# A change to a kernel

A Trainium2 kernel in Tile for eight cores. Each change is traced through the code before it is run; then its result is given, and at the end why.

## The inputs

From the reference program:

~~~python
kernel_name = 'mk_adaln_d2_jaxref_r4_4881b5'
~~~

The reference program's inputs, by name, type and shape, before any split over the cores:

~~~text
L0_attn_query: bfloat16 [4, 1024, 256]
L0_attn_Wq: bfloat16 [256, 256]
L0_attn_bq: bfloat16 [256]
L0_attn_Wk: bfloat16 [256, 256]
L0_attn_bk: bfloat16 [256]
L0_attn_Wv: bfloat16 [256, 256]
L0_attn_bv: bfloat16 [256]
L0_attn_Wo: bfloat16 [256, 256]
L0_attn_bo: bfloat16 [256]
L0_attn_conv_w: bfloat16 [16, 16, 3]
L0_attn_conv_b: bfloat16 [16]
L0_ffn_W_fc: bfloat16 [1024, 256]
L0_ffn_W_proj: bfloat16 [256, 1024]
L0_c: bfloat16 [4, 256]
L0_wmod: bfloat16 [256, 1536]
L1_attn_Wq: bfloat16 [256, 256]
L1_attn_bq: bfloat16 [256]
L1_attn_Wk: bfloat16 [256, 256]
L1_attn_bk: bfloat16 [256]
L1_attn_Wv: bfloat16 [256, 256]
L1_attn_bv: bfloat16 [256]
L1_attn_Wu: bfloat16 [256, 256]
L1_attn_bu: bfloat16 [256]
L1_attn_Wo: bfloat16 [256, 256]
L1_attn_bo: bfloat16 [256]
L1_attn_scale: bfloat16 [256]
L1_ffn_Wg: bfloat16 [256, 8]
L1_ffn_W1: bfloat16 [8, 256, 512]
L1_ffn_W2: bfloat16 [8, 256, 512]
L1_ffn_W3: bfloat16 [8, 512, 256]
L1_c: bfloat16 [4, 256]
L1_wmod: bfloat16 [256, 1536]
~~~

## The kernel

This version passes the check below. Parts that the changes do not touch are left out, as marked.

~~~python
import numpy as np
from concourse import mybir
import concourse.bass as bass
from concourse.masks import make_identity
F32 = mybir.dt.float32
F16 = mybir.dt.float16
BF = mybir.dt.bfloat16
FR = mybir.dt.float32r
A = mybir.ActivationFunctionType
O = mybir.AluOpType
AX = mybir.AxisListType.X
THETA = None
def _spike_count(y):
    mem, s = 0.0, 0
    for _ in range(5):
        r = 1.0 if mem > 1.0 else 0.0
        mem = 0.9 * mem + y - r
        s += mem > 1.0
    return s
def _thresholds():
    th = []
    for j in range(1, 6):
        lo, hi = 0.0, 4.0
        for _ in range(80):
            mid = 0.5 * (lo + hi)
            if _spike_count(mid) >= j:
                hi = mid
            else:
                lo = mid
        th.append(lo)
    return th
def input_shard_spec():
    b = ("core_a", "core_b")
    return {
        "L0_attn_query": (b, None, None),
        "L0_c": (b, None),
        "L1_c": (b, None),
        "L0_attn_conv_w": ("hbm", None, None),
    }
# ... lines 40 to 43 left out
    pid = nc.partition_id()
    hf = pid % 2
# ... lines 46 to 55 left out
def _body(tc, nc, ins, out, pid, hf, flag_dram, cp, mp, wp):
    pe, act, dve, pool, sp = nc.tensor, nc.scalar, nc.vector, nc.gpsimd, nc.sync
    x_in = ins["L0_attn_query"]
    orecv = cp.tile([128, 8, 448], BF, name="orecv")
    srecv = cp.tile([128, 8, 256], BF, name="srecv")
    yrecv = [cp.tile([128, 8, 512], BF, name="yrecv%d" % i) for i in range(2)]
    orecv7 = cp.tile([128, 8, 64], BF, name="orecv7")
# ... lines 63 to 65 left out
    s0 = scm.__enter__()
    def load(name, shape, src, eng=sp, dtype=BF, pool_=cp):
        t = pool_.tile(shape, dtype, name=name)
        eng.dma_start(out=t[:], in_=src)
        return t
    def stash(dst, src, eng=sp):
        eng.dma_start(out=dst, in_=src)
        return dst
    def part(t, lo_, a):
        return lambda f: t[:].rearrange("p r f -> p (r f)")[:, lo_ : lo_ + a * f].rearrange("p (a f) -> p a f", a=a)
    c0 = load("c0", [128, 2], ins["L0_c"][0].rearrange("(a p) -> p a", p=128))
    xt = s0.tile([128, 8, 256], BF, name="xt")
    def load_x(n):
        sp.dma_start(out=xt[:, 4 * n : 4 * n + 4, :].rearrange("p (g z) e -> p g (z e)", z=2),
                     in_=x_in[0, n * 512 : n * 512 + 512, :].rearrange("(g p z) e -> p g (z e)", p=128, z=2))
# ... lines 81 to 87 left out
    flg = cp.tile([128, 4], F32, name="flg")
# ... lines 89 to 91 left out
    wv = s0.tile([128, 2, 256], BF, name="wv")
    bv0 = cp.tile([128, 2], BF, name="bv0")
    for i in range(2):
        rows = bass.ds(hf * 128 if i == 0 else 128 - hf * 128, 128)
# ... lines 96 to 99 left out
    xo = mp.tile([128, 4, 256], BF, name="xo")
    sp.dma_start(out=xo[:], in_=x_in[0, bass.ds(hf * 512, 512), :].rearrange("(j p) e -> p j e", p=128))
    wo = cp.tile([128, 2, 256], BF, name="wo")
# ... lines 103 to 106 left out
    bvu1 = cp.tile([1, 512], BF, name="bvu1")
# ... lines 108 to 110 left out
    mw1 = cp.tile([128, 8, 2, 512], BF, name="mw1")
    mw2 = cp.tile([128, 8, 2, 512], BF, name="mw2")
# ... lines 113 to 116 left out
    QT = kp.tile([128, 2, 1024], FR, name="QT")
    Kp = kp.tile([128, 2, 1026], F32, name="Kp")
    V = kp.tile([128, 8, 8, 17], F16, name="V")
    xT = s0.tile([128, 2, 1024], BF, name="xT")
    rbc = s0.tile([128, 1024], F32, name="rbc")
    wt = cp.tile([128, 2, 24], F32, name="wt")
    wfcT = cp.tile([128, 2, 1024], BF, name="wfcT")
    wpjT = cp.tile([128, 8, 256], BF, name="wpjT")
    woTg = cp.tile([128, 2, 256], F16, name="woTg")
    l1T = {n: cp.tile([128, 2, 256], BF, name="l1T" + n) for n in ("Wq", "Wk")}
    l1vuT = cp.tile([128, 2, 512], BF, name="l1vuT")
    l1oT = cp.tile([128, 2, 256], F16, name="l1oT")
    sched = tc.manual_schedule()
    sched.__enter__()
    id32 = cp.tile([128, 128], F32, name="id32")
    id16 = cp.tile([128, 128], F16, name="id16")
    idb = cp.tile([128, 128], BF, name="idb")
# ... lines 134 to 136 left out
    idr = cp.tile([128, 128], FR, name="idr")
    dve.tensor_copy(idr[:], id32[:])
    phalf = cp.tile([128, 8], F32, name="phalf")
    pool.memset(phalf[:], -0.5)
    nbk = cp.tile([128, 2], F32, name="nbk")
    qb0 = cp.tile([128, 2], F32, name="qb0")
    sel = cp.tile([16, 256], BF, name="sel")
# ... lines 144 to 146 left out
    ones_row = cp.tile([1, 128], F16, name="ones_row")
    pool.memset(ones_row[:], 1.0)
    pool.memset(V[:], 1.0)
    cmask = cp.tile([128, 128], F32, name="cmask")
    pool.memset(cmask[:], 1.0)
    pool.affine_select(out=cmask[:], in_=cmask[:], pattern=[[1, 128]], compare_op=O.is_ge, fill=0.0, base=0, channel_multiplier=-1)
    bmask = cp.tile([128, 4, 32], F32, name="bmask")
# ... lines 154 to 156 left out
    def rstd_of(var_ap, n, tag):
        v = wp.tile([128, 8], F32, name="rv_" + tag, tag="rv")
        r = wp.tile([128, 8], F32, name="rr_" + tag, tag="rr", bufs=4)
        pool.tensor_scalar(v[:, :n], var_ap, 1e-5, 1.0, op0=O.add, op1=O.mult)
        pool.tensor_tensor(r[:, :n], v[:, :n], phalf[:, :n], op=O.pow)
        return r
    def stats(src, mv):
        st = wp.tile([128, 6], F32, name="bst", tag="bst", bufs=4)
        dve.bn_stats(st[:], src)
        dve.bn_aggr(mv, st[:])
    def vcopy(d, s):
        dve.tensor_copy(d, s)
    def acopy(d, s):
        act.activation(d, s, A.Copy)
    def silu_col(c, tag):
        t = cp.tile([128, 2], F32, name="sct" + tag)
        cf = cp.tile([128, 2], F32, name="scf" + tag)
        s = cp.tile([128, 2], F32, name="scs" + tag)
        s2 = cp.tile([128, 2, 2], F16, name="scp" + tag)
        act.activation(t[:], c[:], A.Tanh, scale=0.5)
        dve.tensor_scalar(cf[:], c[:], 0.5, None, op0=O.mult)
        dve.scalar_tensor_tensor(s[:], t[:], 1.0, cf[:], op0=O.add, op1=O.mult)
        dve.tensor_copy(s2[:, 0, :], s[:])
        dve.tensor_tensor(s2[:, 1, :], s[:], s2[:, 0, :], op=O.subtract)
        return s2
    def bias_cols():
        pool.tensor_scalar(nbk[:], bk0[:], -1.0, 0.0, op0=O.mult, op1=O.add)
        pool.tensor_scalar(qb0[:], bq0[:], 0.25, 0.0, op0=O.mult, op1=O.add)
    def columns_mm(ps, s2, wsl, vs):
        for i, v in enumerate(vs):
            for hh in range(2):
                for k in range(2):
                    pe.matmul(ps[:, 2 * i + hh : 2 * i + hh + 1], lhsT=wsl(v)[:, k, hh * 128 : hh * 128 + 128],
                              rhs=s2[:, 0, k : k + 1], start=k == 0, stop=k == 1)
    def columns_out(ps, n, tag):
        cols = cp.tile([128, n], F32, name="cols" + tag)
        dve.tensor_copy(cols[:], ps[:, 0:n])
        for i in range(2, n, 4):
            dve.tensor_scalar(cols[:, i : i + 2], cols[:, i : i + 2], 1.0, None, op0=O.add)
        return cols
    def gates_mm(ps, s2, wsl):
        for g_, v in enumerate((2, 5)):
            i = 0
            for z_ in range(2):
                for k in range(2):
                    pe.matmul(ps[:, g_ * 256 : g_ * 256 + 256], lhsT=s2[:, z_, k : k + 1].to_broadcast([128, 128]), rhs=wsl(v)[:, k, :], start=i == 0, stop=i == 3)
                    i += 1
    pcm = tc.psum_pool(name="ps0", bufs=2)
    pp = pcm.__enter__()
    def transpose_x(n):
        ps = pp.tile([128, 2, 4, 128], BF, name="trx", tag="trw")
        for k in range(2):
            for jj in range(4):
                pe.transpose(ps[:, k, jj, :], xt[:, 4 * n + jj, k * 128 : k * 128 + 128], idb[:])
        for k in range(2):
            acopy(xT[:, k, n * 512 : n * 512 + 512].rearrange("c (g p z) -> c g z p", g=2, z=2), ps[:, k].rearrange("c (g z) p -> c g z p", g=2))
    mv = cp.tile([128, 8, 2], F32, name="mv0")
    r = cp.tile([128, 8], F32, name="r0")
    r2 = cp.tile([128, 2, 8], F16, name="r2")
    def x_stats(n, js_of):
        js = slice(4 * n, 4 * n + 4)
        st = {}
        for j in js_of:
            st[j] = wp.tile([128, 6], F32, name="bst", tag="bst", bufs=4)
            dve.bn_stats(st[j][:], xt[:, j, :])
        for j in js_of:
            dve.bn_aggr(mv[:, j, :], st[j][:])
        if js_of[-1] % 4 != 3:
            return
        pool.tensor_scalar(r[:, js], mv[:, js, 1], 1e-5, 1.0, op0=O.add, op1=O.mult)
        pool.tensor_tensor(r[:, js], r[:, js], phalf[:, js], op=O.pow)
    def r_split(n):
        js = slice(4 * n, 4 * n + 4)
        dve.tensor_copy(r2[:, 0, js], r[:, js])
        dve.tensor_tensor(r2[:, 1, js], r[:, js], r2[:, 0, js], op=O.subtract)
    def r_row(n):
        pr = pp.tile([128, 512], F32, name="pr", tag="prj")
        for j in range(4):
            for z_ in range(2):
                jj = 4 * n + j
                pe.matmul(pr[:, j * 128 : j * 128 + 128], lhsT=r2[:, z_, jj : jj + 1].to_broadcast([128, 128]), rhs=id16[:], start=z_ == 0, stop=z_ == 1)
        acopy(rbc[:, n * 512 : n * 512 + 512].rearrange("c (g p z) -> c g z p", g=2, z=2), pr[:].rearrange("c (g z p) -> c g z p", g=2, z=2))
    rs = cp.tile([128, 2, 3, 2], F32, name="rs")
    nmean = cp.tile([128, 3, 2], F32, name="nmean")
    prow = pp.tile([128, 512], F32, name="prow", tag="prow", bufs=1)
    rows = yrecv[1][:].rearrange("p r f -> p (r f)")[:, 0:1024].bitcast(F32)
    def shift(i, w, a):
        junk = s0.tile([128, 256], BF, name="wjunk", tag="wjunk", bufs=2)
        dve.scalar_tensor_tensor(junk[:], rows[:, 0:256], 1.0, w[:, a, :], op0=O.mult, op1=O.mult, accum_out=rs[:, 1, i, a : a + 1])
    def scaled(i, w, a, src=None):
        src = rows if src is None else src
        wf = s0.tile([128, 256], F32, name="wf", tag="wf", bufs=4)
        dve.scalar_tensor_tensor(wf[:], src[:, 256:512], 1.0, w[:, a, :], op0=O.add, op1=O.mult, accum_out=rs[:, 0, i, a : a + 1])
        return wf
    def means(i, n_=2):
        dve.tensor_scalar(nmean[:, i, 0:n_], rs[:, 0, i, 0:n_], -1.0 / 256.0, None, op0=O.mult)
    def part_hi(i, a, wf):
        h = s0.tile([128, 256], F16, name="wh", tag="wh", bufs=4)
        act.activation(h[:], wf[:], A.Identity, bias=nmean[:, i, a : a + 1])
        return h
    def part_lo(i, a, wf, h):
        l = s0.tile([128, 256], F16, name="wl", tag="wl", bufs=4)
        dve.scalar_tensor_tensor(l[:], wf[:], nmean[:, i, a : a + 1], h[:], op0=O.add, op1=O.subtract)
        return l
    def weight_T(i, parts, lo_copy):
        ts = []
        for z_ in range(2):
            t = s0.tile([128, 2, 256], F16, name="wT%d%d" % (i, z_))
            ps = pp.tile([128, 2, 2, 128], F16, name="trq", tag="trw")
            for a in range(2):
                for k in range(2):
                    pe.transpose(ps[:, k, a, :], parts[z_][a][:, k * 128 : k * 128 + 128], id16[:])
            (lo_copy if z_ else acopy)(t[:].rearrange("p k (a f) -> p (k a) f", a=2), ps[:].rearrange("p k a f -> p (k a) f"))
            ts.append(t)
        return ts
    def project(w, m, n):
        ps = pp.tile([128, 512], F32, name="prj", tag="prj")
        i = 0
        for z_ in range(2):
            for k in range(2):
                pe.matmul(ps[:], lhsT=w[z_][:, k, m * 128 : m * 128 + 128], rhs=xT[:, k, n * 512 : n * 512 + 512], start=i == 0, stop=i == 3)
                i += 1
        return ps
    def k_out(m, n):
        ps = project(wkT, m, n)
        dve.tensor_tensor(Kp[:, m, 1 + n * 512 : 513 + n * 512], ps[:], rbc[:, n * 512 : n * 512 + 512], op=O.mult)
    def k_pads():
        for m in range(2):
            act.activation(Kp[:, m, 0:1026:1025], pshift[:, 2 + m : 3 + m].to_broadcast([128, 2]), A.Identity, scale=-1.0, bias=nbk[:, m : m + 1])
    def q_mm(m, n):
        ps = pp.tile([128, 512], F32, name="prj", tag="prj" if n else "trw")
        half = bass.ds(512 - hf * 512 if n else hf * 512, 512)
        i = 0
        for z_ in range(2):
            for k in range(2):
                pe.matmul(ps[:], lhsT=wqT[z_][:, k, m * 128 : m * 128 + 128], rhs=xT[:, k, half], start=i == 0, stop=i == 3)
                i += 1
        return ps
    def q_evac(ps, m, n):
        half = bass.ds(512 - hf * 512 if n else hf * 512, 512)
        qf = s0.tile([128, 512], F32, name="qf", tag="qf", bufs=2)
        dve.tensor_tensor(qf[:], ps[:], rbc[:, half], op=O.mult)
        act.activation(QT[:, m, n * 512 : n * 512 + 512], qf[:], A.Identity, scale=0.25, bias=bq[:, m : m + 1])
    Kc = {}
    def conv_steps(o, m, eng, lo=0, hi=1024):
        if m == 0:
            Kc[o] = kp.tile([128, 2, 1024], FR, name="kc", tag="kc", bufs=4)
        taps = [Kp[:, m, t : t + 1024] for t in range(3)]
        w = [wt[:, m, 3 * o + t : 3 * o + t + 1] for t in range(3)]
        kc = Kc[o]
        dst = lambda c=slice(0, 1024): kc[:, m, c]
        if eng is dve and o != 0:
            a = kp.tile([128, 1024], F32, name="cva", tag="cva", bufs=2)
            steps = []
            w_ = 512 if o == 1 else 256
            for h in range(lo, hi, w_):
                c = slice(h, h + w_)
                steps.append(
                    (
                        lambda c=c: act.activation(a[:, c], taps[1][:, c], A.Copy, scale=w[1]),
                        lambda c=c: dve.scalar_tensor_tensor(a[:, c], taps[0][:, c], w[0], a[:, c], op0=O.mult, op1=O.add),
                        lambda c=c: dve.scalar_tensor_tensor(dst(c), taps[2][:, c], w[2], a[:, c], op0=O.mult, op1=O.add),
                    )
                )
            out_, prev = [], lambda: None
            for s_, f, g in steps:
                out_ += [lambda s_=s_, p_=prev: (p_(), s_()), f]
                prev = g
            return out_ + [prev]
        if eng is dve:
            a = kp.tile([128, 1024], F32, name="cva", tag="cva", bufs=2)
            b = kp.tile([128, 1024], F32, name="cpa", tag="cpa", bufs=1)
            c, e = slice(0, 768), slice(768, 1024)
            def last():
                pool.tensor_scalar(b[:, 0:256], taps[0][:, e], w[0], 0.0, op0=O.mult, op1=O.add)
                pool.tensor_scalar(b[:, 256:512], taps[1][:, e], w[1], 0.0, op0=O.mult, op1=O.add)
                pool.tensor_scalar(b[:, 512:768], taps[2][:, e], w[2], 0.0, op0=O.mult, op1=O.add)
                pool.tensor_tensor(b[:, 0:256], b[:, 0:256], b[:, 256:512], op=O.add)
                pool.tensor_tensor(dst(e), b[:, 0:256], b[:, 512:768], op=O.add)
            return [
                lambda: (act.activation(a[:, c], taps[1][:, c], A.Copy, scale=w[1]), last()),
                lambda: dve.scalar_tensor_tensor(a[:, c], taps[0][:, c], w[0], a[:, c], op0=O.mult, op1=O.add),
                lambda: dve.scalar_tensor_tensor(dst(c), taps[2][:, c], w[2], a[:, c], op0=O.mult, op1=O.add),
            ]
        a = kp.tile([128, 1024], F32, name="cpa", tag="cpa", bufs=1)
        b = kp.tile([128, 1024], F32, name="cpb", tag="cpb", bufs=1)
        c = slice(lo, hi)
        return [
            lambda: pool.tensor_scalar(a[:, c], taps[0][:, c], w[0], 0.0, op0=O.mult, op1=O.add),
            lambda: pool.tensor_scalar(b[:, c], taps[1][:, c], w[1], 0.0, op0=O.mult, op1=O.add),
            lambda: pool.tensor_tensor(a[:, c], a[:, c], b[:, c], op=O.add),
            lambda: pool.tensor_scalar(b[:, c], taps[2][:, c], w[2], 0.0, op0=O.mult, op1=O.add),
            lambda: pool.tensor_tensor(dst(c), a[:, c], b[:, c], op=O.add),
        ]
    def conv(o, m, eng, lo=0, hi=1024):
        for f in conv_steps(o, m, eng, lo, hi):
            f()
    zero = s0.tile([128, 512], BF, name="zero")
    dve.memset(zero[:], 0.0)
    pz = pp.tile([128, 512], F32, name="pz", tag="warm", bufs=1)
    def warm(n_):
        for _ in range(n_):
            pe.matmul(pz[:], lhsT=idb[:], rhs=zero[:], start=True, stop=True)
    def fc_T(k):
        ps = pp.tile([128, 8, 128], BF, name="trf", tag="trf", bufs=1)
        for a in range(8):
            pe.transpose(ps[:, a, :], wfc[:, a, k * 128 : k * 128 + 128], idb[:])
        return lambda: acopy(wfcT[:, k, :].rearrange("p (a f) -> p a f", a=8), ps[:])
    def pj_T(a):
        ps = pp.tile([128, 8, 128], BF, name="trf", tag="trf", bufs=1)
        for f in range(8):
            pe.transpose(ps[:, f, :], wpj[:, a, f * 128 : f * 128 + 128], idb[:])
        return lambda: acopy(wpjT[:, :, a * 128 : a * 128 + 128], ps[:])
# ... lines 370 to 377 left out
    psa = pp.tile([128, 4], F32, name="psa", tag="small", bufs=1)
    columns_mm(psa, s_0, lambda v: wm0a[:, :, 0:256], (0,))
    sa16 = cp.tile([128, 2], F16, name="sa16")
# ... lines 381 to 386 left out
    psr = pp.tile([128, 2, 2, 2, 128], BF, name="psr", tag="trw")
# ... lines 388 to 406 left out
    pshift = pp.tile([128, 4], F32, name="pshift", tag="small", bufs=1)
# ... lines 408 to 412 left out
    pw = pp.tile([128, 2, 24], F32, name="pw", tag="prow", bufs=1)
# ... lines 414 to 416 left out
    bq = cp.tile([128, 2], F32, name="bq")
# ... lines 418 to 454 left out
    wvT = s0.tile([128, 2, 128], F16, name="wvT")
    cv = cp.tile([128, 2], F32, name="cv")
    pcm.__exit__(None, None, None)
    def v_T(ps):
        for k in range(2):
            pe.transpose(ps[:, k, :], vh[:, k * 128 : k * 128 + 128], id16[:])
        acopy(wvT[:], ps[:])
    def v_out(ps):
        for j in range(8):
            for k in range(2):
                pe.matmul(ps[:, j, :], lhsT=xT[:, k, :].rearrange("c (g p z) -> c g z p", g=4, z=2)[:, j // 2, j % 2, :], rhs=wvT[:, k, :], start=k == 0, stop=k == 1)
        dve.tensor_tensor(V[:, :, :, 0:16], ps[:].rearrange("p j (o d) -> p j o d", o=8), r[:].unsqueeze(2).unsqueeze(3).to_broadcast([128, 8, 8, 16]), op=O.mult)
    def q_own():
        for m in range(2):
            act.activation(QT[:, m, 0:512], qown[:, m, :], A.Identity, scale=0.25, bias=bq[:, m : m + 1])
    gbo = cp.tile([128, 256], F32, name="gbo")
    Own = mp.tile([128, 4, 8, 16], F16, name="Own")
    Oo = mp.tile([128, 4, 7, 16], F16, name="Oo")
    Oo7 = mp.tile([128, 4, 16], F16, name="Oo7")
    ORDER = [4, 5, 6, 7, 0, 1, 2, 3]
    units = [(o, q) for o in range(8) for q in ORDER]
    w0 = lambda v: wm0b[:, :, v * 256 - 512 : v * 256 - 256]
    with (
        tc.psum_pool(name="psS", bufs=3, reuse_waits="tile") as pS,
        tc.psum_pool(name="psT", bufs=1, reuse_waits="tile") as pT,
        tc.psum_pool(name="psO", bufs=1, reuse_waits="tile") as pO,
        tc.sbuf_pool(name="att", bufs=3, reuse_waits="tile") as ap,
    ):
        P, PT, OP = {}, {}, {}
        Obank = pO.tile([128, 512], F32, name="Obank")
        Oacc = Obank[:, 256:460].rearrange("p (s d) -> p s d", d=17)
        def scores(i):
            o, q = units[i]
            S = pS.tile([128, 1024], F32, name="S", tag="S")
            for m in range(2):
                for n in range(2):
                    pe.matmul(S[:, n * 512 : n * 512 + 512], lhsT=QT[:, m, q * 128 : q * 128 + 128], rhs=Kc[o][:, m, n * 512 : n * 512 + 512], start=m == 0, stop=m == 1)
            nm = ap.tile([128, 1], F32, name="nm", tag="nm", bufs=4)
            dve.tensor_reduce(nm[:], S[:], axis=AX, op=O.max, negate=True)
            return S, nm
        def expo(i, S, nm):
            P[i] = ap.tile([128, 1024], F16, name="P", tag="P", bufs=3)
            act.activation(P[i][:], S[:], A.Exp, bias=nm[:])
        def transp(i, between):
            if i < n - 2:
                t = pT.tile([128, 256], FR, name="pt", tag="pt")
                ps = Obank[:, 0:256].bitcast(FR), t[:]
            else:
                ps = [pS.tile([128, 256], FR, name="ptl", tag="S")[:] for _ in range(2)]
            for g in range(4):
                pe.transpose(ps[g // 2][:, g % 2 * 128 : g % 2 * 128 + 128], P[i][:].bitcast(FR)[:, g * 128 : g * 128 + 128], idr[:])
            PT[i] = ap.tile([128, 1024], F16, name="PT", tag="PT", bufs=3)
            act.activation(PT[i][:, 0:512], ps[0].bitcast(F16), A.Copy)
            if between:
                between()
            dve.tensor_copy(PT[i][:, 512:1024], ps[1].bitcast(F16))
            del P[i]
        def av(i):
            o, q = units[i]
            for kb in range(8):
                pe.matmul(Oacc[:, i // 4 % 3 * 4 + i % 4, :], lhsT=PT[i][:].rearrange("k (g q z) -> k g z q", g=4, z=2)[:, kb // 2, kb % 2, :], rhs=V[:, kb, o, :], start=kb == 0, stop=kb == 7)
            del PT[i]
        raw = {}
        def norm_o(i):
            o, q = units[i]
            if q not in (7, 3):
                return []
            s_ = 4 if q == 7 else 0
            if s_:
                raw[o] = ap.tile([128, 8, 17], F32, name="raw_o", tag="raw_o", bufs=3), ap.tile([128, 8], F32, name="rc", tag="rc")
            raw_o, rc = raw[o]
            g = i // 4 % 3 * 4
            steps = [lambda: dve.tensor_copy(raw_o[:, s_ : s_ + 4], Oacc[:, g : g + 4])]
            todo = (s_,) if o == 7 else () if s_ else (0, 4)
            if not todo:
                return steps
            c = slice(s_, s_ + 4) if o == 7 else slice(0, 8)
            eng = pool if o < 7 else dve
            def scale():
                dve.reciprocal(rc[:, c], raw_o[:, c, 16])
                for s1 in todo:
                    dst_o = Own[:, :, o, :] if s1 == 0 else Oo[:, :, o, :] if o < 7 else Oo7[:]
                    eng.tensor_tensor(dst_o, raw_o[:, s1 : s1 + 4, 0:16], rc[:, s1 : s1 + 4].unsqueeze(2).to_broadcast([128, 4, 16]), op=O.mult)
            return steps + [scale]
        gate0 = cp.tile([128, 512], F32, name="gate0")
        cols0 = cp.tile([128, 4], F32, name="cols0")
        dgb = cp.tile([128, 2, 128], F16, name="dgb")
        woT = s0.tile([128, 512], BF, name="woT")
        def side_gate():
            ps = pS.tile([128, 1024], F32, name="psg", tag="S")
            pw_ = ps[:, 640:896].bitcast(BF)
            gates_mm(ps[:, 0:512], s_0, w0)
            columns_mm(ps[:, 512:520], s_0, w0, (3, 4))
            for k in range(2):
                for a in range(2):
                    pe.transpose(pw_[:, (k * 2 + a) * 128 : (k * 2 + a) * 128 + 128], wo[:, a, k * 128 : k * 128 + 128], idb[:])
            acopy(gate0[:], ps[:, 0:512])
            acopy(cols0[:], ps[:, 512:516])
            acopy(woT[:], pw_)
        def gate_pool():
            sg = s0.tile([128, 512], F32, name="sg", tag="qf", bufs=2)
            ng = s0.tile([128, 512], F32, name="ng", tag="qf", bufs=2)
            pool.tensor_scalar(sg[:], gate0[:], 0.0, 0.5, op0=O.is_ge, op1=O.subtract)
            pool.tensor_scalar(ng[:], gate0[:], -2.0, 0.0, op0=O.mult, op1=O.max)
            pool.tensor_scalar(gate0[:], gate0[:], 2.0, 0.0, op0=O.mult, op1=O.max)
            pool.tensor_tensor(gate0[:], gate0[:], ng[:], op=O.add)
            pool.tensor_scalar(gate0[:], gate0[:], 0.5, 1.0, op0=O.max, op1=O.mult)
            pool.tensor_tensor(gate0[:], gate0[:], sg[:], op=O.mult)
            pool.tensor_scalar(cols0[:, 2:4], cols0[:, 2:4], 1.0, 1.0, op0=O.add, op1=O.mult)
            for k in range(2):
                pool.tensor_tensor(woTg[:, k, :], woT[:, k * 256 : k * 256 + 256], gate0[:, 0:256], op=O.mult)
            pool.tensor_tensor(gbo[:], bo0[:], gate0[:, 0:256], op=O.mult)
            pool.tensor_scalar(sg[:, 0:256], gate0[:, 256:512], 0.2, 0.0, op0=O.mult, op1=O.add)
            for m in range(2):
                pool.tensor_tensor(dgb[:, m, :], sg[:, m * 128 : m * 128 + 128], id32[:], op=O.mult)
        def side_cv():
            for a in range(2):
                shift(2, wv, a)
            dve.tensor_tensor(cv[:], rs[:, 1, 2, :], bv0[:], op=O.add)
        for f in c10[2:]:
            f()
        for m in range(2):
            conv(2, m, pool)
        on_dve = {1: (1, 1, 0, 1024), 7: (3, 0, 0, 1024), 40: (6, 1, 512, 1024), 47: (7, 1, 512, 1024)}
        pieces = []
        n = len(units)
        for i in range(n + 4):
            if i in on_dve:
                o, m, lo, hi = on_dve[i]
                pieces = conv_steps(o, m, dve, lo, hi)
            if pieces and (i < 8 or i % 4 != 3):
                pieces.pop(0)()
            if i == 8:
                conv(3, 1, pool)
            if i in (13, 20, 28, 36):
                o = {13: 4, 20: 5, 28: 6, 36: 7}[i]
                conv(o, 0, pool)
                conv(o, 1, pool, 0, 512 if o > 5 else 1024)
            if i == 30:
                side_cv()
            if i == 38:
                gate_pool()
            if i == 38:
                orecv6 = orecv[:]
                cc_cm = tc.collective(replica_groups=[list(range(8))], shared_outs=[orecv[:], orecv7[:], srecv[:], yrecv[0][:], yrecv[1][:]], sems=6)
                cc = cc_cm.__enter__()
            if i == 2:
                v_out(pS.tile([128, 8, 128], F32, name="psv", tag="S"))
            if i == 2:
                q_own()
            if i == 3:
                side_gate()
            sc = scores(i) if i < n else None
            if i == 0:
                v_T(pS.tile([128, 2, 128], F16, name="trv", tag="S"))
            if 0 <= i - 4 < n:
                av(i - 4)
            nrm = norm_o(i - 4) if i >= 4 else []
            if 0 <= i - 2 < n:
                transp(i - 2, nrm.pop(0) if nrm else None)
            for f in nrm:
                f()
            if sc:
                expo(i, *sc)
            if i - 4 == n - 9:
                cc.remote_dma_broadcast_einops(orecv6, Oo[:].rearrange("p j o d -> p (j o d)").bitcast(BF), remote_sem=cc.sems[0], repeat="R p f -> S p R f")
            if i - 4 == n - 5:
                cc.remote_dma_broadcast_einops(orecv7[:], Oo7[:].rearrange("p j d -> p (j d)").bitcast(BF), remote_sem=cc.sems[1], repeat="R p f -> S p R f")
    scm.__exit__(None, None, None)
    kcm.__exit__(None, None, None)
    lcm = tc.sbuf_pool(name="late", bufs=1, reuse_waits="tile")
    mp = lcm.__enter__()
    l1w = {n: mp.tile([128, 2, 256], BF, name="l1" + n) for n in ("Wk", "Wq", "Wv", "Wu", "Wo")}
    c1 = load("c1", [128, 2], ins["L1_c"][0].rearrange("(a p) -> p a", p=128), pool_=mp)
    bq1 = load("bq1", [128, 2], ins["L1_attn_bq"][:].rearrange("(a p) -> p a", p=128), pool_=mp)
    bk1 = load("bk1", [128, 2], ins["L1_attn_bk"][:].rearrange("(a p) -> p a", p=128), pool_=mp)
    sc1 = load("sc1", [128, 2], ins["L1_attn_scale"][:].rearrange("(a p) -> p a", p=128), pool_=mp)
    bo1 = load("bo1", [128, 256], ins["L1_attn_bo"][:].rearrange("(a p) -> a p", a=1).broadcast_to([128, 256]), pool_=mp)
    wm1 = mp.tile([128, 2, 1536], BF, name="wm1")
    sp.dma_start(out=wm1[:], in_=ins["L1_wmod"][:, :].rearrange("(a p) f -> p a f", p=128))
    for n, t in l1w.items():
        sp.dma_start(out=t[:], in_=ins["L1_attn_" + n][:, :].rearrange("(a p) f -> p a f", p=128))
    mw3 = mp.tile([128, 8, 4, 256], BF, name="mw3")
    tpc = tc.psum_pool(name="tail", bufs=1, reuse_waits="tile")
    pp = tpc.__enter__()
    def bank(name, shape, dtype=F32):
        return pp.tile(shape, dtype, name=name, tag="b", bufs=7)
    warm_ps = pp.tile([128, 512], F32, name="warm_ps")
    def warm(k):
        for _ in range(k):
            pe.matmul(warm_ps[:], lhsT=idb[:], rhs=wfcT[:, 0, 0:512], start=True, stop=True)
    def tmp(name, shape, dtype, bufs=2):
        return mp.tile(shape, dtype, name=name, tag=name, bufs=bufs)
    def halves(name, shape, dtype, tag=None):
        return [mp.tile(shape, dtype, name=name + str(h), tag=(tag or name) + str(h)) for h in range(2)]
# ... lines 650 to 654 left out
    def ln_stats(h, x, tag):
        m_ = tmp("mvn", [128, 2, 2], F32, 4)
        r = tmp("rst", [128, 2], F32, 4)
        st = tmp("bst2", [128, 2, 6], F32)
        for jj in range(2):
            dve.bn_stats(st[:, jj, :], x[h][:, jj, :])
        for jj in range(2):
            dve.bn_aggr(m_[:, jj, :], st[:, jj, :])
        dve.tensor_scalar(r[:], m_[:, :, 1], 1e-5, None, op0=O.add)
        pool.tensor_tensor(r[:], r[:], phalf[:, 0:2], op=O.pow)
        mvs[tag, h], rst[tag, h] = m_, r
    def ln_T(h, x, cols, ci, dst, tag):
        ln_out(h, cols, ci, dst, ln_mid(h, x, tag))
    def ln_x(h, x, tag):
        xn = tmp("xn", [128, 2, 256], F16)
        m_, r = mvs[tag, h], rst[tag, h]
        for jj in range(2):
            dve.tensor_scalar(xn[:, jj, :], x[h][:, jj, :], m_[:, jj, 0:1], r[:, jj : jj + 1], op0=O.subtract, op1=O.mult)
        return xn
    def ln_mid(h, x, tag, xn=None):
        xn = xn or ln_x(h, x, tag)
        pt = [bank("pt", [128, 2, 128], F16) for k in range(2)]
        for k in range(2):
            for jj in range(2):
                pe.transpose(pt[k][:, jj, :], xn[:, jj, k * 128 : k * 128 + 128], id16[:])
        return pt
    def ln_out(h, cols, ci, dst, pt, both=False):
        for k in range(2):
            src = pt[k][:].rearrange("p j f -> p (j f)")
            if k and both:
                dve.tensor_scalar(dst[h][:, k, :], src, cols[:, ci + 2 + k : ci + 3 + k], cols[:, ci + k : ci + k + 1], op0=O.mult, op1=O.add)
            else:
                act.activation(dst[h][:, k, :], src, A.Identity, scale=cols[:, ci + 2 + k : ci + 3 + k], bias=cols[:, ci + k : ci + k + 1])
    orot = mp.tile([128, 4, 8, 16], F16, name="orot")
    OT = halves("OT", [128, 2, 256], F16)
    cc.wait_inc(cc.sems[0], 16, acquire=[orecv6])
    cc.wait_inc(cc.sems[1], 16, acquire=[orecv7[:]])
    for hd, src in ((slice(0, 7), orecv6), (slice(7, 8), orecv7[:])):
        peer = src.rearrange("p (b h) f -> p b h f", h=2)
        dve.tensor_copy(orot[:, :, hd, :].rearrange("p j o d -> p j (o d)").bitcast(BF), peer[:, bass.ds(pid // 2, 1), bass.ds(1 - hf, 1), :].rearrange("p a b (j f) -> p (a b j) f", j=4))
    xob = mp.tile([128, 4, 256], F32, name="xob")
    for h in range(2):
        b_ = slice(2 * h, 2 * h + 2)
        pool.tensor_tensor(xob[:, b_], xo[:, b_], gbo[:].unsqueeze(1).to_broadcast([128, 2, 256]), op=O.add)
    dve.tensor_copy(mw3[:, 0:8:4, 0, 0:1], orot[:, 0, 0, 0:2].unsqueeze(2))
    for h in range(2):
        e = slice(4 * h, 4 * h + 4)
        sp.dma_start(out=mw3[:, e], in_=ins["L1_ffn_W3"][e].rearrange("x (a p) f -> p x a f", p=128))
    def out_T(h):
        pt = bank("pto", [128, 2, 2, 128], F16)
        for k, o_ in enumerate((Own, orot)):
            for jj in range(2):
                pe.transpose(pt[:, k, jj, :], o_[:, 2 * h + jj].rearrange("p o d -> p (o d)"), id16[:])
        for k in range(2):
            act.activation(OT[h][:, k, :], pt[:, k].rearrange("p j f -> p (j f)"), A.Identity, bias=cv[:, k : k + 1])
    def out_proj(h):
        px = bank("px", [128, 2, 256])
        for jj in range(2):
            for k in range(2):
                pe.matmul(px[:, jj, :], lhsT=OT[h][:, k, jj * 128 : jj * 128 + 128], rhs=woTg[:, k, :], start=k == 0, stop=k == 1)
        dve.tensor_tensor(x1[h][:], px[:], xob[:, 2 * h : 2 * h + 2, :], op=O.add)
    def transw(blocks):
        ps = bank("trw", [128, 8, 128], BF)
        for i, b in enumerate(blocks):
            pe.transpose(ps[:, i, :], b, idb[:])
        return ps
    def prep_kq():
        for n in ("Wk", "Wq"):
            ps = transw([l1w[n][:, a, k * 128 : k * 128 + 128] for k in range(2) for a in range(2)])
            acopy(l1T[n][:].rearrange("p k (a f) -> p (k a) f", a=2), ps[:, 0:4, :])
    def prep_vu():
        ps = transw([l1w[n][:, a, k * 128 : k * 128 + 128] for k in range(2) for n in ("Wv", "Wu") for a in range(2)])
        acopy(l1vuT[:].rearrange("p k (i a f) -> p (k i a) f", i=2, a=2), ps[:])
    w1 = lambda v: wm1[:, :, v * 256 : v * 256 + 256]
    gate1 = cp.tile([128, 512], F32, name="gate1")
    gbo1 = mp.tile([128, 256], F32, name="gbo1")
    x2b = halves("x2b", [128, 2, 256], F32, "x1")
    bqf = cp.tile([128, 4], F32, name="bqf")
    sc1f = cp.tile([128, 2], F32, name="sc1f")
    woTr = mp.tile([128, 4, 128], BF, name="woTr")
    def prep_cols():
        pc1 = bank("pc1", [128, 8])
        columns_mm(pc1, s_1, w1, (0, 1, 3, 4))
        return columns_out(pc1, 8, "1")
    def prep_gate():
        pg1 = bank("pg1", [128, 512])
        gates_mm(pg1, s_1, w1)
        act.activation(graw[:], pg1[:], A.Copy)
        act.activation(gabs[:], graw[:], A.Abs, scale=2.0)
        pso = transw([l1w["Wo"][:, a, k * 128 : k * 128 + 128] for k in range(2) for a in range(2)])
        acopy(woTr[:], pso[:, 0:4, :])
    def prep_gate_pool():
        pool.tensor_scalar(graw[:], graw[:], 0.0, 0.5, op0=O.is_ge, op1=O.subtract)
        pool.tensor_scalar(gabs[:], gabs[:], 0.5, 1.0, op0=O.max, op1=O.mult)
        pool.tensor_tensor(gate1[:], graw[:], gabs[:], op=O.mult)
        for k in range(2):
            t = tmp("wog", [128, 256], F32)
            pool.tensor_scalar(t[:], woTr[:, 2 * k : 2 * k + 2, :].rearrange("p a f -> p (a f)"), sc1f[:, k : k + 1], 1.0, op0=O.mult, op1=O.mult)
            pool.tensor_tensor(l1oT[:, k, :], t[:], gate1[:, 0:256], op=O.mult)
        pool.tensor_tensor(gbo1[:], bo1[:], gate1[:, 0:256], op=O.mult)
    def x2_bias():
        for h in range(2):
            pool.tensor_tensor(x2b[h][:], x2[h][:], gbo1[:].unsqueeze(1).to_broadcast([128, 2, 256]), op=O.add)
    hid = halves("hid", [128, 8, 256], BF)
    y16 = halves("y16", [128, 2, 256], F16)
    def fc(h, lo, hi):
        for g in fc_mm(h, lo, hi):
            g()
    def fc_mm(h, lo, hi):
        sq = []
        for f in range(lo, hi, 2):
            ph = bank("ph", [128, 2, 256])
            for ff in range(2):
                for k in range(2):
                    pe.matmul(ph[:, ff, :], lhsT=wfcT[:, k, (f + ff) * 128 : (f + ff) * 128 + 128], rhs=h2[h][:, k, :], start=k == 0, stop=k == 1)
            rl = tmp("rl", [128, 2, 256], F16, 4)
            act.activation(rl[:], ph[:], A.Relu)
            sq.append(lambda f=f, rl=rl: dve.tensor_tensor(hid[h][:, f : f + 2, :], rl[:], rl[:], op=O.mult))
        return sq
    def proj(h):
        py = bank("py", [128, 2, 256])
        for m in range(2):
            for f in range(8):
                pe.matmul(py[:, m, :], lhsT=wpjT[:, f, m * 128 : m * 128 + 128], rhs=hid[h][:, f, :], start=f == 0, stop=f == 7)
        acopy(y16[h][:], py[:])
    def spike_masks(h):
        mk = tmp("mk", [128, 5, 2, 256], F16)
        for t in range(5):
            dve.tensor_scalar(mk[:, t], y16[h][:], theta[t], None, op0=O.is_gt)
        return mk
    def spike_mm(mk):
        px = bank("px2", [128, 2, 256])
        for jj in range(2):
            for m in range(2):
                for t in range(5):
                    pe.matmul(px[:, jj, m * 128 : m * 128 + 128], lhsT=mk[:, t, m, jj * 128 : jj * 128 + 128], rhs=dgb[:, m, :], start=t == 0, stop=t == 4)
        return px
    s_1 = silu_col(c1, "1")
    dve.tensor_copy(sc1f[:], sc1[:])
    dve.tensor_copy(bqf[:, 0:2], bq1[:])
    dve.tensor_copy(bqf[:, 2:4], bk1[:])
    warm(3)
    out_T(0)
    out_T(1)
    warm(1)
    out_proj(0)
    ln_stats(0, x1, "a")
# ... lines 802 to 804 left out
    cols1 = prep_cols()
    warm(6)
    pt0 = ln_mid(0, x1, "a")
    warm(3)
    ln_out(0, cols0, 0, h2, pt0, True)
    pt1 = ln_mid(1, x1, "a")
# ... lines 811 to 832 left out
    qk = {(n, h): mp.tile([128, 2, 256], F16, name=n + str(h)) for n in ("q1", "k1") for h in range(2)}
# ... lines 834 to 836 left out
    St = mp.tile([128, 4, 2, 128], BF, name="St")
    def kq_mm(h, n):
        w = l1T["Wk"] if n == "k1" else l1T["Wq"]
        ps = bank("pqk", [128, 2, 256])
        for m in range(2):
            for k in range(2):
                pe.matmul(ps[:, m, :], lhsT=w[:, k, m * 128 : m * 128 + 128], rhs=h3[h][:, k, :], start=k == 0, stop=k == 1)
        return ps
    late_q = []
    def kq_out(h, n, ps, late=False):
        bi = 2 if n == "k1" else 0
        e = tmp("eluE", [128, 2, 256], F16)
        for m in range(2):
            act.activation(e[:, m, :], ps[:, m, :], A.Exp, bias=bqf[:, bi + m : bi + m + 1])
        def rest():
            dve.tensor_scalar(e[:], e[:], 1.0, 1.0, op0=O.min, op1=O.subtract)
            for m in range(2):
                dve.scalar_tensor_tensor(qk[n, h][:, m, :], ps[:, m, :], bqf[:, bi + m : bi + m + 1], e[:, m, :], op0=O.add, op1=O.max)
        late_q.append(rest) if late else rest()
    def vu_mm(h, i):
        ps = bank("pvu", [128, 2, 256])
        c = slice(i * 256, i * 256 + 256)
        for jj in range(2):
            for k in range(2):
                pe.matmul(ps[:, jj, :], lhsT=h3[h][:, k, jj * 128 : jj * 128 + 128], rhs=l1vuT[:, k, c], start=k == 0, stop=False)
            pe.matmul(ps[:, jj, :], lhsT=ones_row[:], rhs=bvu1[:, c], start=False, stop=True)
        return ps
    def vu_out(h, dst, ps):
        act.activation(dst[h][:], ps[:], A.Silu)
    def k_nat(h):
        pt = bank("ptk", [128, 2, 2, 128], F16)
        for jj in range(2):
            for m in range(2):
                pe.transpose(pt[:, jj, m, :], qk["k1", h][:, m, jj * 128 : jj * 128 + 128], id16[:])
        dve.tensor_copy(kn[h][:].rearrange("p j (m f) -> p j m f", m=2), pt[:])
    def state(js):
        ps = bank("Sps", [128, 2, 128])
        for m in range(2):
            c = slice(m * 128, m * 128 + 128)
            for j in js:
                pe.matmul(ps[:, m, :], lhsT=kn[j // 2][:, j % 2, c], rhs=vv[j // 2][:, j % 2, c], start=j == 0, stop=j == js[-1])
        dve.tensor_tensor(St[:, js[-1]], ps[:], bmask[:].rearrange("p a b -> p (a b)").unsqueeze(1).to_broadcast([128, 2, 128]), op=O.mult)
    ET = {}
    def energies(h, on_pool=()):
# ... lines 881 to 886 left out
        et = mp.tile([128, 4, 4, 128], BF, name="et", tag="hid%d" % h)
        for hl in range(4):
            mask = cmask[:].unsqueeze(1).to_broadcast([128, 4, 128])
            if hl in on_pool:
                er = mp.tile([128, 4, 128], BF, name="er", tag="rl", bufs=4)
# ... lines 892 to 897 left out
    half2 = mp.tile([128, 2], F32, name="half2")
# ... lines 899 to 925 left out
    def l1_out(h):
        l1_T(h)
        l1_mm(h)
    def l1_T(h):
        pt = bank("ptz", [128, 2, 2, 128], BF)
        for jj in range(2):
            for m in range(2):
                pe.transpose(pt[:, m, jj, :], z[h][:, jj, m * 128 : m * 128 + 128], idb[:])
        (acopy if h else vcopy)(zT[h][:].rearrange("p m (j f) -> p m j f", j=2), pt[:])
    def l1_mm(h):
        px = bank("px3", [128, 2, 256])
        for jj in range(2):
            for m in range(2):
                pe.matmul(px[:, jj, :], lhsT=zT[h][:, m, jj * 128 : jj * 128 + 128], rhs=l1oT[:, m, :], start=m == 0, stop=m == 1)
        dve.tensor_scalar(rm[h][:], rm[h][:], 1.0 / 16.0, 1e-8, op0=O.mult, op1=O.add)
        dve.reciprocal(rm[h][:], rm[h][:])
        for jj in range(2):
            dve.scalar_tensor_tensor(x3[h][:, jj, :], px[:, jj, :], rm[h][:, jj : jj + 1], x2b[h][:, jj, :], op0=O.mult, op1=O.add)
# ... lines 944 to 968 left out
    state([0])
    cc.wait_inc(cc.sems[2], 16, acquire=[srecv[:]])
    Rm = mp.tile([128, 2, 128], BF, name="Rm")
    first = srecv[:].rearrange("p (b h) f -> p b h f", h=2)[:, :, 0, :]
# ... lines 973 to 1009 left out
        w_ = nb * 128
# ... lines 1011 to 1015 left out
        for w, ps in ((mw1, pa), (mw2, pb)):
# ... lines 1017 to 1025 left out
        py = bank("pym", [128, nb, 256])
# ... lines 1027 to 1052 left out
    dst = out[:, :, :].rearrange("b (h j p) e -> j p (b h) e", h=2, j=4, p=128)
    def send(g):
        h, j0, nb = groups[g]
        buf = ylast[j0] if h else yrecv[0][:]
        sem = cc.sems[3 + g]
        cc.remote_dma_broadcast_einops(buf, ys[h][:, j0 : j0 + nb, :].rearrange("p j e -> p (j e)"), remote_sem=sem, repeat="R p f -> S p R f")
        cc.wait_inc(sem, 16, acquire=[buf])
        for q in range(nb):
            sp.dma_start(out=dst[2 * h + j0 + q], in_=buf if nb == 1 else buf.rearrange("p r (j e) -> p j r e", j=2)[:, q])
# ... lines 1062 to 1073 left out
    steps = [(g, e) for g in range(3) for e in range(8)]
# ... lines 1075 to 1091 left out
~~~

## The check

Each version is built for the chip and then run in the instruction-level simulator with its race detector on. The run must end, and the outputs must be finite and agree with the reference within bounds. A version can fail by a data race, a semaphore race, a deadlock, NaN or inf, wrong values, a read of memory that it has not written, or a refusal by the build. The simulator fills memory that was never written with NaN and refuses most reads of bytes that still belong to an earlier tile. Tile gives a tile its slot at its first write; tiles of one tag take their slots in the order in which the code first writes them, while other ready work may be reordered; a deadlock over slots is found when the kernel is built.

## Change 1, to the kernel above

~~~diff
--- before.py
+++ after.py
@@ -307,22 +307,24 @@
         dst = lambda c=slice(0, 1024): kc[:, m, c]
         if eng is dve and o != 0:
             a = kp.tile([128, 1024], F32, name="cva", tag="cva", bufs=2)
-            steps = []
-            w_ = 512 if o == 1 else 256
-            for h in range(lo, hi, w_):
-                c = slice(h, h + w_)
-                steps.append(
-                    (
-                        lambda c=c: act.activation(a[:, c], taps[1][:, c], A.Copy, scale=w[1]),
-                        lambda c=c: dve.scalar_tensor_tensor(a[:, c], taps[0][:, c], w[0], a[:, c], op0=O.mult, op1=O.add),
-                        lambda c=c: dve.scalar_tensor_tensor(dst(c), taps[2][:, c], w[2], a[:, c], op0=O.mult, op1=O.add),
-                    )
-                )
-            out_, prev = [], lambda: None
-            for s_, f, g in steps:
-                out_ += [lambda s_=s_, p_=prev: (p_(), s_()), f]
-                prev = g
-            return out_ + [prev]
+            first = lambda c: act.activation(a[:, c], taps[1][:, c], A.Copy, scale=w[1])
+            gs = []
+            n_ = {1: 2, 3: 6, 6: 4, 7: 6}[o]
+            at = [lo + (hi - lo) * j // n_ for j in range(n_ + 1)]
+            done = lo
+            for j in range(n_):
+                c = slice(at[j], at[j + 1])
+                if c.stop > done:
+                    e = slice(done, hi if hi - done <= 512 else done + 512)
+                    done = e.stop
+                    gs.append(lambda e=e: first(e))
+                if c.stop > done:
+                    e2 = slice(done, hi)
+                    done = hi
+                    gs.append(lambda e=e2: first(e))
+                gs.append(lambda c=c: dve.scalar_tensor_tensor(a[:, c], taps[0][:, c], w[0], a[:, c], op0=O.mult, op1=O.add))
+                gs.append(lambda c=c: dve.scalar_tensor_tensor(dst(c), taps[2][:, c], w[2], a[:, c], op0=O.mult, op1=O.add))
+            return gs
         if eng is dve:
             a = kp.tile([128, 1024], F32, name="cva", tag="cva", bufs=2)
             b = kp.tile([128, 1024], F32, name="cpa", tag="cpa", bufs=1)
@@ -471,6 +473,7 @@
     Own = mp.tile([128, 4, 8, 16], F16, name="Own")
     Oo = mp.tile([128, 4, 7, 16], F16, name="Oo")
     Oo7 = mp.tile([128, 4, 16], F16, name="Oo7")
+    orot = mp.tile([128, 4, 8, 16], F16, name="orot")
     ORDER = [4, 5, 6, 7, 0, 1, 2, 3]
     units = [(o, q) for o in range(8) for q in ORDER]
     w0 = lambda v: wm0b[:, :, v * 256 - 512 : v * 256 - 256]
@@ -496,9 +499,9 @@
             P[i] = ap.tile([128, 1024], F16, name="P", tag="P", bufs=3)
             act.activation(P[i][:], S[:], A.Exp, bias=nm[:])
         def transp(i, between):
-            if i < n - 2:
+            if i != n - 2:
                 t = pT.tile([128, 256], FR, name="pt", tag="pt")
-                ps = Obank[:, 0:256].bitcast(FR), t[:]
+                ps = (pS.tile([128, 256], FR, name="ptl", tag="S")[:] if i == n - 1 else Obank[:, 0:256].bitcast(FR)), t[:]
             else:
                 ps = [pS.tile([128, 256], FR, name="ptl", tag="S")[:] for _ in range(2)]
             for g in range(4):
@@ -517,24 +520,25 @@
         raw = {}
         def norm_o(i):
             o, q = units[i]
-            if q not in (7, 3):
+            n_ = 2 if o == 7 and q < 4 else 4
+            if q % n_ != n_ - 1:
                 return []
-            s_ = 4 if q == 7 else 0
-            if s_:
+            s_ = q - n_ + 1
+            if q == 7:
                 raw[o] = ap.tile([128, 8, 17], F32, name="raw_o", tag="raw_o", bufs=3), ap.tile([128, 8], F32, name="rc", tag="rc")
             raw_o, rc = raw[o]
-            g = i // 4 % 3 * 4
-            steps = [lambda: dve.tensor_copy(raw_o[:, s_ : s_ + 4], Oacc[:, g : g + 4])]
-            todo = (s_,) if o == 7 else () if s_ else (0, 4)
+            g = i // 4 % 3 * 4 + s_ % 4
+            steps = [lambda: dve.tensor_copy(raw_o[:, s_ : s_ + n_], Oacc[:, g : g + n_])]
+            todo = ((s_, n_),) if o == 7 else () if s_ else ((0, 4), (4, 4))
             if not todo:
                 return steps
-            c = slice(s_, s_ + 4) if o == 7 else slice(0, 8)
+            c = slice(s_, s_ + n_) if o == 7 else slice(0, 8)
             eng = pool if o < 7 else dve
             def scale():
                 dve.reciprocal(rc[:, c], raw_o[:, c, 16])
-                for s1 in todo:
-                    dst_o = Own[:, :, o, :] if s1 == 0 else Oo[:, :, o, :] if o < 7 else Oo7[:]
-                    eng.tensor_tensor(dst_o, raw_o[:, s1 : s1 + 4, 0:16], rc[:, s1 : s1 + 4].unsqueeze(2).to_broadcast([128, 4, 16]), op=O.mult)
+                for a, k in todo:
+                    dst_o = Own[:, a : a + k, o, :] if a < 4 else Oo[:, :, o, :] if o < 7 else Oo7[:]
+                    eng.tensor_tensor(dst_o, raw_o[:, a : a + k, 0:16], rc[:, a : a + k].unsqueeze(2).to_broadcast([128, k, 16]), op=O.mult)
             return steps + [scale]
         gate0 = cp.tile([128, 512], F32, name="gate0")
         cols0 = cp.tile([128, 4], F32, name="cols0")
@@ -553,11 +557,11 @@
             acopy(woT[:], pw_)
         def gate_pool():
             sg = s0.tile([128, 512], F32, name="sg", tag="qf", bufs=2)
-            ng = s0.tile([128, 512], F32, name="ng", tag="qf", bufs=2)
+            ng = jw[:].rearrange("p a f -> p (a f)")
             pool.tensor_scalar(sg[:], gate0[:], 0.0, 0.5, op0=O.is_ge, op1=O.subtract)
-            pool.tensor_scalar(ng[:], gate0[:], -2.0, 0.0, op0=O.mult, op1=O.max)
+            pool.tensor_scalar(ng, gate0[:], -2.0, 0.0, op0=O.mult, op1=O.max)
             pool.tensor_scalar(gate0[:], gate0[:], 2.0, 0.0, op0=O.mult, op1=O.max)
-            pool.tensor_tensor(gate0[:], gate0[:], ng[:], op=O.add)
+            pool.tensor_tensor(gate0[:], gate0[:], ng, op=O.add)
             pool.tensor_scalar(gate0[:], gate0[:], 0.5, 1.0, op0=O.max, op1=O.mult)
             pool.tensor_tensor(gate0[:], gate0[:], sg[:], op=O.mult)
             pool.tensor_scalar(cols0[:, 2:4], cols0[:, 2:4], 1.0, 1.0, op0=O.add, op1=O.mult)
@@ -567,21 +571,27 @@
             pool.tensor_scalar(sg[:, 0:256], gate0[:, 256:512], 0.2, 0.0, op0=O.mult, op1=O.add)
             for m in range(2):
                 pool.tensor_tensor(dgb[:, m, :], sg[:, m * 128 : m * 128 + 128], id32[:], op=O.mult)
-        def side_cv():
+        jw = s0.tile([128, 2, 256], F32, name="jw", tag="qf", bufs=2)
+        def cv_products():
             for a in range(2):
-                shift(2, wv, a)
-            dve.tensor_tensor(cv[:], rs[:, 1, 2, :], bv0[:], op=O.add)
+                pool.tensor_tensor(jw[:, a], rows[:, 0:256], wv[:, a, :], op=O.mult)
+        def cv_sums():
+            for a in range(2):
+                act.activation(jw[:, a], jw[:, a], A.Copy, accum_out=rs[:, 1, 2, a : a + 1])
+            pool.tensor_tensor(cv[:], rs[:, 1, 2, :], bv0[:], op=O.add)
         for f in c10[2:]:
             f()
         for m in range(2):
             conv(2, m, pool)
-        on_dve = {1: (1, 1, 0, 1024), 7: (3, 0, 0, 1024), 40: (6, 1, 512, 1024), 47: (7, 1, 512, 1024)}
+        on_dve = {1: (1, 1, 0, 1024), 6: (3, 0, 0, 1024), 29: (6, 1, 640, 1024), 39: (7, 1, 512, 1024)}
         pieces = []
         n = len(units)
-        for i in range(n + 4):
+        avs = {i: [i - 4] for i in range(4, n - 2)}
+        avs.update({n - 2: [n - 6, n - 5], n - 1: [n - 4], n: [n - 3], n + 1: [n - 2], n + 2: [n - 1]})
+        for i in range(n + 3):
             if i in on_dve:
                 o, m, lo, hi = on_dve[i]
-                pieces = conv_steps(o, m, dve, lo, hi)
+                pieces += conv_steps(o, m, dve, lo, hi)
             if pieces and (i < 8 or i % 4 != 3):
                 pieces.pop(0)()
             if i == 8:
@@ -589,11 +599,10 @@
             if i in (13, 20, 28, 36):
                 o = {13: 4, 20: 5, 28: 6, 36: 7}[i]
                 conv(o, 0, pool)
-                conv(o, 1, pool, 0, 512 if o > 5 else 1024)
-            if i == 30:
-                side_cv()
+                conv(o, 1, pool, 0, {6: 640, 7: 512}.get(o, 1024))
             if i == 38:
                 gate_pool()
+                cv_products()
             if i == 38:
                 orecv6 = orecv[:]
                 cc_cm = tc.collective(replica_groups=[list(range(8))], shared_outs=[orecv[:], orecv7[:], srecv[:], yrecv[0][:], yrecv[1][:]], sems=6)
@@ -607,18 +616,26 @@
             sc = scores(i) if i < n else None
             if i == 0:
                 v_T(pS.tile([128, 2, 128], F16, name="trv", tag="S"))
-            if 0 <= i - 4 < n:
-                av(i - 4)
-            nrm = norm_o(i - 4) if i >= 4 else []
+            nrm = []
+            for k in avs.get(i, ()):
+                av(k)
+                nrm += norm_o(k)
+            if i == n + 2:
+                cc.wait_inc(cc.sems[0], 16, acquire=[orecv6])
+                cc.wait_inc(cc.sems[1], 16, acquire=[orecv7[:]])
+                for hd, src in ((slice(0, 7), orecv6), (slice(7, 8), orecv7[:])):
+                    peer = src.rearrange("p (b h) f -> p b h f", h=2)
+                    dve.tensor_copy(orot[:, :, hd, :].rearrange("p j o d -> p j (o d)").bitcast(BF), peer[:, bass.ds(pid // 2, 1), bass.ds(1 - hf, 1), :].rearrange("p a b (j f) -> p (a b j) f", j=4))
+                cv_sums()
             if 0 <= i - 2 < n:
                 transp(i - 2, nrm.pop(0) if nrm else None)
             for f in nrm:
                 f()
             if sc:
                 expo(i, *sc)
-            if i - 4 == n - 9:
+            if i == n - 5:
                 cc.remote_dma_broadcast_einops(orecv6, Oo[:].rearrange("p j o d -> p (j o d)").bitcast(BF), remote_sem=cc.sems[0], repeat="R p f -> S p R f")
-            if i - 4 == n - 5:
+            if i == n - 2:
                 cc.remote_dma_broadcast_einops(orecv7[:], Oo7[:].rearrange("p j d -> p (j d)").bitcast(BF), remote_sem=cc.sems[1], repeat="R p f -> S p R f")
     scm.__exit__(None, None, None)
     kcm.__exit__(None, None, None)
@@ -685,13 +702,7 @@
                 dve.tensor_scalar(dst[h][:, k, :], src, cols[:, ci + 2 + k : ci + 3 + k], cols[:, ci + k : ci + k + 1], op0=O.mult, op1=O.add)
             else:
                 act.activation(dst[h][:, k, :], src, A.Identity, scale=cols[:, ci + 2 + k : ci + 3 + k], bias=cols[:, ci + k : ci + k + 1])
-    orot = mp.tile([128, 4, 8, 16], F16, name="orot")
     OT = halves("OT", [128, 2, 256], F16)
-    cc.wait_inc(cc.sems[0], 16, acquire=[orecv6])
-    cc.wait_inc(cc.sems[1], 16, acquire=[orecv7[:]])
-    for hd, src in ((slice(0, 7), orecv6), (slice(7, 8), orecv7[:])):
-        peer = src.rearrange("p (b h) f -> p b h f", h=2)
-        dve.tensor_copy(orot[:, :, hd, :].rearrange("p j o d -> p j (o d)").bitcast(BF), peer[:, bass.ds(pid // 2, 1), bass.ds(1 - hf, 1), :].rearrange("p a b (j f) -> p (a b j) f", j=4))
     xob = mp.tile([128, 4, 256], F32, name="xob")
     for h in range(2):
         b_ = slice(2 * h, 2 * h + 2)
@@ -793,8 +804,8 @@
     dve.tensor_copy(sc1f[:], sc1[:])
     dve.tensor_copy(bqf[:, 0:2], bq1[:])
     dve.tensor_copy(bqf[:, 2:4], bk1[:])
-    warm(3)
     out_T(0)
+    warm(1)
     out_T(1)
     warm(1)
     out_proj(0)
~~~

### Trace

1. Hunks in order:
   - `conv_steps`, DVE branch: a flat list `gs`, chunk counts `n_ = {1: 2, 3: 6, 6: 4, 7: 6}[o]`, ACT chunks of up to 512 columns. Touches `cva`, `Kc[o]` (tag `kc`, 4 slots).
   - `orot` moves to the earlier `mp` pool, 1 KiB per partition.
   - `transp`: i = n-1 now uses one `ptl` from tag S plus `pt`; only i = n-2 uses two from tag S.
   - `norm_o`: pairs instead of fours for o = 7, q < 4.
   - `gate_pool`: `ng` becomes a view of `jw` (tag `qf`).
   - `side_cv` splits into `cv_products` and `cv_sums`.
   - `on_dve` start points change, `pieces +=`, new `avs` table, loop of n+3 trips.
   - The pool conv of o = 6, m = 1 covers 640 columns.
   - The `cc.wait_inc` pair and the `orot` copies move into trip n+2; the broadcast trips are rewritten.
   - `warm(3)` goes and a `warm(1)` comes in between the two `out_T` calls.

2. Chunk ranges. For o = 1, `at` = 0, 512, 1024; ACT writes 0:512 before the first pair and 512:1024 before the second. For o = 3, `at` = 0, 170, 341, 512, 682, 853, 1024; the second ACT chunk is emitted at j = 3, where 682 > 512. For o = 6, lo = 640 and the steps are 96 wide; one ACT chunk covers 640:1024. For o = 7, `at` = 512, 597, 682, 768, 853, 938, 1024; one ACT chunk covers 512:1024. Every DVE chunk lies inside an ACT chunk already emitted. List lengths are 2+4 = 6, 2+12 = 14, 1+8 = 9 and 1+12 = 13.

3. Are the pieces all popped before their head's scores? The pop line is `if pieces and (i < 8 or i % 4 != 3): pieces.pop(0)()`, ahead of `scores(i)` in the trip. Head o is first read at i = 8o.
   - o = 1: six pops at i = 1 to 6; needed at 8. In time.
   - o = 3: appended at 6 behind the last piece of o = 1, which trip 6 pops. Then 7; 8, 9, 10; 12, 13, 14; 16, 17, 18; 20, 21, 22; 24. That is 1+3+3+3+3+1 = 14, and the last runs in trip 24 just ahead of `scores(24)`. In time with nothing to spare.
   - o = 6: appended at 29, after `conv(6, 0)` created `Kc[6]` at 28. Pops at 29, 30; 32, 33, 34; 36, 37, 38 make eight. Trip 39 does not pop. The ninth goes in trip 40, needed at 48. In time.
   - o = 7: appended at 39 behind that one left-over piece. Its own pops are 41, 42 (2); 44, 45, 46 (5); 48, 49, 50 (8); 52, 53, 54 (11); 56 (12); 57 (13).

4. The o = 7 list is: ACT, then f0, g0, f1, g1, f2, g2, f3, g3, f4, g4, f5, g5. Piece 11 is g4, so columns up to 938 are written by trip 54. Piece 12, in trip 56, is f5, which only updates `a`. Piece 13, g5, writes `dst(938:1024)` in trip 57. A cross-check on the total: from 29 to 56 the popping trips number 2+3+3+3+3+3+3+1 = 21, against 9+13 = 22 pieces. One piece is short.

5. Does anything else write those columns before trip 56? At i = 36 the call is `conv(o, 1, pool, 0, {6: 640, 7: 512}.get(o, 1024))`, so the pool covers only 0:512 of m = 1 for o = 7. `conv(7, 0, pool)` covers m = 0. No other printed line writes `Kc[7]`. `scores(56)` has o = 56 // 8 = 7 and reads `rhs=Kc[o][:, m, n * 512 : n * 512 + 512]`; with m = 1, n = 1 that includes 938:1024. The matmul precedes the write in the code, so Tile orders the write after the read rather than before it.

6. What do those bytes hold? `kc` has four slots and eight tiles are created in head order, so `Kc[7]` reuses a slot of an earlier head, by rotation `Kc[3]`. The 86 columns of m = 1 still carry the earlier tile's bytes. The simulator refuses such a read, so this is met before a value comparison.

7. Tail of the AV work. `PT[k]` is made in trip k+2. The `avs` entries are n-2: 58 and 59 (made in 60 and 61), n-1: 60 (62), n: 61 (63), n+1: 62 (64), n+2: 63 (65). Each is made in a strictly earlier trip. Correct order.

8. `norm_o` for o = 7: unit 59 has q = 7, n_ = 4, s_ = 4, g = 59//4%3*4 + 0 = 8. Unit 61 has q = 1, s_ = 0, g = 0; unit 63 has q = 3, s_ = 2, g = 2. These match the Oacc indices 0 to 3 of units 60 to 63. `raw[7]` is made at q = 7. For o < 7, q = 3 still scales both halves.

9. Broadcasts: the first is at i = 59, where `av(55)` and its scale write the last part of `Oo`; the second is at i = 62, after the unit-59 scale writes `Oo7`. Both sources are complete. The waits on `sems[0]` and `sems[1]` are in trip 66, after both sends, and still precede the `orot` copies.

10. `jw`: `gate_pool` writes `sg`, then `jw`, then reads it as `ng`; `cv_products` overwrites it on the same engine, and `cv_sums` reads it at trip 66. Two `qf` slots hold `sg` and `jw`. `rows` is read at 38 ahead of the collective that takes `yrecv[1]`. GpSimd operands here are all SBUF, as the Trainium skill requires of that engine. `cv` is written before `out_T` reads it.

11. `transp(63)` uses one tag-S tile and `pt`; pS 6 banks, pT 1 and pO 1 make 8, unchanged. No space trouble shows in the printed lines.

12. Weighing: the only fault found is certain on every schedule. `scores(56)` reads `Kc[7][:, 1, 938:1024]` one trip before g5 writes it. Expected first failure: a read of bytes still belonging to an earlier tile. Should that go unnoticed, wrong scores for that unit would follow.

Verdict before the run: it reads memory that it has not written, or goes out of bounds (chance of passing: 4 in 100).

### Result

The version read memory that it had not written, or went out of bounds.

~~~text
concourse.bass_interp.WorkerFailure: Worker process crashed during simulation: 1 (exit code 1), 2 (exit code 1), 3 (exit code 1), 4 (exit code 1), 5 (exit code 1), 6 (exit code 1), 7 (exit code 1), 8 (exit code 1)
Worker 1 raised RuntimeError: Attempt to read data for sbuf tensor kc_1582 (id: 252) accessed memory that's potentially conflicting with
- kc_728 (line 303, id: 134)
(The other workers' errors are in this exception's `raised`, and on stderr.)
~~~

## Trying a fix

Steps 3 to 6 found this: kc_1582 is head 7's tile, refused because columns 938:1024 of m = 1 still belong to kc_728, likely Kc[3]. A repair must empty the queue before scores(56); five chunks for o = 7 do so, with the late starts kept.

~~~diff
--- before.py
+++ after.py
@@ -310,5 +310,5 @@
             first = lambda c: act.activation(a[:, c], taps[1][:, c], A.Copy, scale=w[1])
             gs = []
-            n_ = {1: 2, 3: 6, 6: 4, 7: 6}[o]
+            n_ = {1: 2, 3: 6, 6: 4, 7: 5}[o]
             at = [lo + (hi - lo) * j // n_ for j in range(n_ + 1)]
             done = lo
~~~

Head 7 now has 1 + 10 = 11 pieces behind the one left from head 6. Trips 40 to 54 pop exactly twelve, so the last write precedes scores(56) by two trips. The chunks 512, 614, 716, 819, 921, 1024 stay inside the single ACT chunk, and no tile grows. The remaining risk is a fault hidden in the tail, which this run had not reached: the orot copies, the jw sums or a semaphore race. Chance of passing: 88 in 100.

The patched version was refused by the build.

~~~text
[INTERNAL_ERROR] [NCC_INLA001] Unhandled exception with message: === BIR verification failed ===
Reason: Instruction output is consumed by FP32r matmult I-625 but is not rounded to FP32r
Instruction: I-584
Opcode: Activation
Instruction Source: (Activation: I-584)Source Kernel "test_kernel:timed_kernel"File "kernel.py",line 500
~~~

### A second try, on top of the first

The message no longer names kc; it now comes from the build, so the first patch's effect on the simulation is not shown. Line 500 is act.activation(P[i][:], S[:], A.Exp, bias=nm[:]). Its output is F16; transp reads it through P[i][:].bitcast(FR), so pairs of halves pass for FP32r words that nothing rounded. By counting, I-584 is likely expo(0) and I-625 a transpose in trip 2. The same view stands in the starting kernel, so no line of the change explains why it is refused only now. Rounding would destroy the packed halves, so the repair tried here removes the FP32r claim. A plain F32 view with identity id32 moves the same words; all four PSUM destinations take F32 as well. QT and Kc are written as FR and can stay.

~~~diff
--- before.py
+++ after.py
@@ -501,10 +501,10 @@
         def transp(i, between):
             if i != n - 2:
-                t = pT.tile([128, 256], FR, name="pt", tag="pt")
-                ps = (pS.tile([128, 256], FR, name="ptl", tag="S")[:] if i == n - 1 else Obank[:, 0:256].bitcast(FR)), t[:]
+                t = pT.tile([128, 256], F32, name="pt", tag="pt")
+                ps = (pS.tile([128, 256], F32, name="ptl", tag="S")[:] if i == n - 1 else Obank[:, 0:256]), t[:]
             else:
-                ps = [pS.tile([128, 256], FR, name="ptl", tag="S")[:] for _ in range(2)]
+                ps = [pS.tile([128, 256], F32, name="ptl", tag="S")[:] for _ in range(2)]
             for g in range(4):
-                pe.transpose(ps[g // 2][:, g % 2 * 128 : g % 2 * 128 + 128], P[i][:].bitcast(FR)[:, g * 128 : g * 128 + 128], idr[:])
+                pe.transpose(ps[g // 2][:, g % 2 * 128 : g % 2 * 128 + 128], P[i][:].bitcast(F32)[:, g * 128 : g * 128 + 128], id32[:])
             PT[i] = ap.tile([128, 1024], F16, name="PT", tag="PT", bufs=3)
             act.activation(PT[i][:, 0:512], ps[0].bitcast(F16), A.Copy)
~~~

No FP32r instruction reads P any more, so the quoted rule has no subject, and tile sizes, banks and order stay as they were. The risks are that the F32 transpose does not carry packed halves bit for bit, that the build objects to some other FP32r operand, and that the refusal has a cause outside the printed lines, since the starting kernel passed with the same view. The tail is also not known to be clean. Chance of passing: 66 in 100.

The patched version passed the check.

The run confirms the two patches together, in the simulator; the patched version was not run on a chip. Five chunks cure the read of unwritten columns and give up one of head 7's six. Chunks `6: 3` would also do by count: the last piece would leave in trip 56. The F32 view ended the refusal, but the starting kernel passed with the FR view, so why this version needed it stays unexplained.

## Why change 1 failed

Rule, from the kernel's `if pieces and (i < 8 or i % 4 != 3): pieces.pop(0)()`: at most one piece leaves per popping trip, ahead of `scores(i)`, so every piece up to the last one that writes what `scores(i)` reads must fit the popping trips up to and including trip i. In the starting kernel, `47: (7, 1, 512, 1024)` queued two 256-wide steps as five pieces, the last popped in trip 53. A chip would be harmed: the program itself reads before the write, so unit 56 would get stale keys.

The second message states its own rule: an instruction whose output an FP32r matmul reads must round that output to FP32r. `P` is F16 and was read through `bitcast(FR)`, which the F32 view with `id32` avoids. The starting kernel has the same write and view and passed, so the view alone does not account for the refusal. What brought it about after a change of one chunk count, the runs do not show.

The trace in hindsight. The verdict before the run was right. Steps 3 to 6 decided it, and their counts hold. Also recounted and correct: list lengths 6, 14, 9, 13; head 3's last pop at trip 24; the `avs` trips; unit 59's g = 8; eight PSUM banks. Step 6's "by rotation `Kc[3]`" leans partly on unprinted lines that make the first tiles; the message shows two `kc` tiles but not their heads. The trace did not foresee the build's refusal, and nothing in the change touches the FR view of `P`. The patched version keeps the `avs` order, the `norm_o` pairs, the `jw` reuse and the moved waits, so its pass settles those doubts for the simulator.

To carry over. When work is split into pieces drained one per loop trip, recount the pieces, with those left ahead of them in the queue, against the trips that really drain before the result is first read; the reading trip itself counts where its pop comes before the read.
